# A change to a kernel

A Trainium2 kernel in raw Bass. Each change is traced through the code before it is run; then its result is given, and at the end why.

## The inputs

The reference program's inputs, by name, type and shape:

~~~text
L0_attn_x: float32 [4, 512, 256]
L0_attn_W_K: float32 [16, 128, 256]
L0_attn_W_Q: float32 [16, 128, 256]
L0_attn_W_V: float32 [16, 128, 256]
L0_attn_W_O: float32 [256, 2048]
L0_ffn_down_w: float32 [256, 128]
L0_ffn_down_b: float32 [128]
L0_ffn_up_w: float32 [128, 256]
L0_ffn_up_b: float32 [256]
L0_ffn_router_w: float32 [256, 8]
L0_ffn_router_b: float32 [8]
L0_ffn_shared_w1: float32 [128, 128]
L0_ffn_shared_b1: float32 [128]
L0_ffn_shared_w2: float32 [128, 128]
L0_ffn_shared_b2: float32 [128]
L0_ffn_core_w: float32 [256, 256]
L0_ffn_core_b: float32 [256]
L0_ffn_e0_w1: float32 [128, 128]
L0_ffn_e0_b1: float32 [128]
L0_ffn_e0_w2: float32 [128, 128]
L0_ffn_e0_b2: float32 [128]
L0_ffn_e1_w1: float32 [128, 256]
L0_ffn_e1_b1: float32 [256]
L0_ffn_e1_w2: float32 [256, 128]
L0_ffn_e1_b2: float32 [128]
L0_ffn_e2_w1: float32 [128, 384]
L0_ffn_e2_b1: float32 [384]
L0_ffn_e2_w2: float32 [384, 128]
L0_ffn_e2_b2: float32 [128]
L0_ffn_e3_w1: float32 [128, 512]
L0_ffn_e3_b1: float32 [512]
L0_ffn_e3_w2: float32 [512, 128]
L0_ffn_e3_b2: float32 [128]
L0_ffn_e4_w1: float32 [128, 128]
L0_ffn_e4_b1: float32 [128]
L0_ffn_e4_w2: float32 [128, 128]
L0_ffn_e4_b2: float32 [128]
L0_ffn_e5_w1: float32 [128, 256]
L0_ffn_e5_b1: float32 [256]
L0_ffn_e5_w2: float32 [256, 128]
L0_ffn_e5_b2: float32 [128]
L0_ffn_e6_w1: float32 [128, 384]
L0_ffn_e6_b1: float32 [384]
L0_ffn_e6_w2: float32 [384, 128]
L0_ffn_e6_b2: float32 [128]
L0_ffn_e7_w1: float32 [128, 512]
L0_ffn_e7_b1: float32 [512]
L0_ffn_e7_w2: float32 [512, 128]
L0_ffn_e7_b2: float32 [128]
L0_c: float32 [4, 256]
L0_wmod: float32 [256, 1536]
~~~

## The kernel

This version passes the check below. Parts that the changes do not touch are left out, as marked.

~~~python
from contextlib import ExitStack
import concourse.bass as bass
from concourse import mybir
F32 = mybir.dt.float32
F32R = mybir.dt.float32r
U32 = mybir.dt.uint32
ALU = mybir.AluOpType
ACT = mybir.ActivationFunctionType
AX = mybir.AxisListType
B, S, D, H, DH = 4, 512, 256, 16, 128
NU = B * H
NG = 4
HID = [128, 256, 384, 512, 128, 256, 384, 512]
NC = sum(HID) // 128
# ... lines 15 to 19 left out
EULER = 2.718281828459045
# ... lines 21 to 30 stand in the diff
S_ORDER = [(1, [0, 2]), (0, [3]), (2, [1])]
# ... lines 32 to 34 left out
def attention_plan():
    pre, mid, post = {}, {}, {}
    fill = {}
    def put(where, i, *events):
        where.setdefault(i, []).extend(events)
# ... lines 40 to 54 left out
    for b in range(2):
        fill[54 + 4 * b] = [[("st", B + b, k)] for k in range(4)]
# ... lines 57 to 62 stand in the diff
        ("ld", 2), ("h", 0, 0), ("h", 0, 1), ("wh", 1), ("ld", 3),
        ("q", 0), ("st", 1, 0), ("st", 1, 1), ("k", 0), ("wh", 2), ("ob",), ("ld", 4), ("S", 0), ("st", 1, 2), ("st", 1, 3),
# ... lines 65 to 69 left out
        for ev in events:
            if ev[0] == "wh":
                loads.setdefault(i + 1, []).append(ev[1] + 2)
    for i in range(NU - 3):
        steps = list(fill.get(i, []))
        def add(*events):
# ... lines 76 to 89 left out
        add(("z", i), *(ev for ev in pre.get(i, []) if ev[0] == "wh"), ("tr", i + 2))
        plan += [("ld", n) for n in loads.get(i, [])]
# ... lines 92 to 112 stand in the diff
    put(0, 10, ("wo", last, 1), ("wl", 3), ("nm", 6, 1))
    put(0, 11, ("dn", 1))
# ... lines 115 to 122 stand in the diff
    put(0, 20, ("dt",))
    put(1, 1, ("h2", 3, 0))
# ... lines 125 to 127 left out
    put(1, 5, ("D", 0), ("hs", 0, 0))
    put(1, 7, ("gx", 0, 0), ("hs", 0, 1))
# ... lines 130 to 142 stand in the diff
        if not first:
            put(t, 3, ("D", t))
# ... lines 145 to 148 left out
        put(t, 15 if first else 11, ("gx", t, 0), ("hs", t, 1))
# ... lines 150 to 156 stand in the diff
        m = n - LAG
        if 0 <= m < chunks and EXP_OF(m) != EXP_OF(m + 1) and EXP_OF(m) != (0, 1) or m == FIRST_ACC:
            t, e = EXP_OF(m) if m != FIRST_ACC else (0, 1)
# ... lines 160 to 166 stand in the diff
        if LAG <= n < chunks + LAG:
            plan.append(("w2", m))
        plan += at.get(divmod(n, NC + 1), [])
    plan += [("ug", B - 1, 0), ("ug", B - 1, 1), ("o", B - 1), ("up", B - 1, 0), ("up", B - 1, 1)]
    return plan
# ... lines 172 to 185 stand in the diff
    for n, ev in enumerate(plan):
        if ev[0] in MISC:
# ... lines 188 to 201 left out
    with ExitStack() as ctx:
        def sb(name, cols, dt=F32, parts=128):
            return ctx.enter_context(nc.sbuf_tensor(name, [parts, cols], dt))
        def sem(name):
            return ctx.enter_context(nc.semaphore(name))
        hh, hl = sb("hh", 4096, F32R), sb("hl", 4096, F32R)
        W = [sb("W0", 8192, F32R), sb("W1", 8192, F32R)]
        X = sb("X", 4096)
        tmp = sb("tmp", 1024)
        fb = sb("fb", 1024)
        stage = sb("stage", 2048)
# ... lines 213 to 219 stand in the diff
        mv = sb("mv", 8 + 24)
        rs = sb("rs", 16)
# ... lines 222 to 234 stand in the diff
                return att.enter_context(nc.sbuf_tensor(name, [128, cols], dt))
# ... lines 236 to 243 left out
        ur = sb("ur", 2048, F32R)
        Gr = sb("Gr", 4096, F32R)
# ... lines 246 to 254 stand in the diff
        HID_AT = PS + M[2:]
        ident = cc[:, C_ID:C_ID + 128]
        Yt = gab[:, 1024:2304]
        mask = cc[:, C_MASK:C_MASK + 512]
        s_x = [sem(f"s_x{b}") for b in range(B)]
        s_xh, s_nb = sem("s_xh"), sem("s_nb")
        s_ct, s_wm, s_wm2, s_c, s_b, s_bc, s_g, s_gb = (sem(n) for n in ("s_ct", "s_wm", "s_wm2", "s_c", "s_b", "s_bc", "s_g", "s_gb"))
# ... lines 262 to 264 left out
        mf, mh, me = sem("mf"), sem("mh"), sem("me")
# ... lines 266 to 268 left out
        s_v, s_a, s_mh = sem("s_v"), sem("s_a"), sem("s_mh")
        s_ve, s_r0, s_xn = sem("s_ve"), sem("s_r0"), sem("s_xn")
        s_le, s_ra = sem("s_le"), sem("s_ra")
        s_f1, s_gh, s_gl, s_o, s_ac = (sem(n) for n in ("s_f1", "s_gh", "s_gl", "s_o", "s_ac"))
        s_y, s_hs, s_xg, s_xl = (sem(n) for n in ("s_y", "s_hs", "s_xg", "s_xl"))
        s_g0, s_gz, s_dt, s_dc = (sem(n) for n in ("s_g0", "s_gz", "s_dt", "s_dc"))
        s_z = sem("s_z")
# ... lines 276 to 287 stand in the diff
            if n in CAST_BY_POOL:
# ... lines 289 to 291 left out
        def lo_done(eng, n):
            if n in BY_V:
                eng.wait_ge(s_wd, 1 + BY_V.index(n))
            else:
                eng.wait_ge(s_wl, n)
        def hT(b, k):
            s = slice(b * 1024 + k * 512, b * 1024 + k * 512 + 512)
            return hh[:, s], hl[:, s]
        def hTc(b, k, c):
            s = slice(b * 1024 + k * 512 + c * 128, b * 1024 + k * 512 + c * 128 + 128)
            return hh[:, s], hl[:, s]
        def wt(slot, at, n):
            return W[slot][:, at:at + n], W[slot][:, 4096 + at:4096 + at + n]
# ... lines 305 to 343 left out
        def Gs(n):
            k = (n + 2) % 5
            if k == 4:
                return G4h[:], G4l[:]
            return Gr[:, k * 1024:k * 1024 + 512], Gr[:, k * 1024 + 512:k * 1024 + 1024]
# ... lines 349 to 358 stand in the diff
            return pair[0][:, a:a + n], pair[1][:, a:a + n]
# ... lines 360 to 369 left out
        def piece_after(n):
            if n < 8:
                return None
            if n < 20:
                return ("wo", 8 * (n // 4) - 9, 1)
# ... lines 375 to 381 stand in the diff
            def load(n):
                src, _, _, w = piece(n)
                sp.dma_start(stage[:, (n % 2) * 1024:(n % 2) * 1024 + w], src).then_inc(s_st[n % 2], 16)
            def load_x(b):
                sp.dma_start(X[:, b * 1024:b * 1024 + 1024], x[:, b * 1024:b * 1024 + 1024]).then_inc(s_x[b], 16)
            for n, done in enumerate((s_x[0], s_xh)):
                sp.dma_start(X[:, 512 * n:512 * n + 512], x[:, 512 * n:512 * n + 512]).then_inc(done, 16)
# ... lines 389 to 395 left out
            for ev in plan:
                if ev[0] == "ms":
                    sp.wait_ge(mf, use[ev] + 1)
                    load_x(2)
                    load_x(3)
                elif ev[0] == "ld":
                    n = ev[1]
# ... lines 403 to 414 stand in the diff
                        sp.wait_ge(mf, use[("h2", 1, 1)] + 1)
                    else:
                        sp.wait_ge(s_ac, acc_no[divmod(i - 4, 8)[0], (i - 4) % 8 + 1] + 1)
                    row = i // 8 * 8 + ORDER[i % 8]
                    sp.dma_start(wb_at(i), scw[row:row + 1, :].broadcast_to([128, 512])).then_inc(s_wb[i % 4], 16)
# ... lines 420 to 439 left out
        def _(pool):
# ... lines 441 to 447 left out
            for ev in plan:
# ... lines 449 to 471 left out
                if ev[0] == "mh":
                    pool.wait_ge(s_gd, 32)
                    flat = scr[0].rearrange("(o b) n -> o (b n)", o=1)
                    pool.dma_start(gab[:, 0:1024], flat.broadcast_to([128, 1024])).then_inc(s_g, 16)
                if ev[0] == "acc" and ev[2] > 0 and ev not in OWN:
                    _, t, e = ev
                    i = 8 * t + e - 1
                    pool.wait_ge(s_ac, acc_no[(t, e)] + 1)
# ... lines 480 to 492 stand in the diff
                    pool.wait_ge(s_st[1], 16 * (n // 2 + 1))
                    if piece_after(n):
                        pool.wait_ge(mf, use[piece_after(n)] + 1)
                    pool.tensor_copy(wt(slot, a, w)[0], stage[:, 1024:1024 + w]).then_inc(s_w1, 1)
                if ev[0] == "wh" and ev[1] != 3 and ev[1] not in BY_V or ev[0] == "lo":
                    n = ev[1]
                    _, slot, a, w = piece(n)
                    hi, lo = wt(slot, a, w)
# ... lines 501 to 511 left out
                if ev[0] in ("q", "k") and ev[1] in ONE_PIECE:
                    o = (ev[0] == "k") * 1024
                    pool.wait_ge(me, use[ev] + 1)
                    pool.tensor_tensor(first_block[ev[0]], qk[:, o:o + 128].bitcast(F32), qk[:, o + 512:o + 640].bitcast(F32),
                                       ALU.add).then_inc(s_q0, 1)
                if ev[0] == "pt":
                    u = ev[1]
                    hi, lo = pth[u % 2], ptl[u % 2]
                    for c in range(0 if u == NU - 2 else 2):
# ... lines 521 to 526 stand in the diff
                    pool.wait_ge(mf, use[("h2", 3, 1)] + 1)
                    a, l = hT(t, k)
                    pool.wait_ge(s_xg, 2 * t + k)
                    pool.tensor_tensor(stage[:, 0:512], a.bitcast(F32), l.bitcast(F32), ALU.add).then_inc(s_hs, 1)
# ... lines 531 to 549 left out
        def _(act):
# ... lines 551 to 563 left out
            for ev in plan:
# ... lines 565 to 608 left out
                elif kind in ("q", "k", "v", "z"):
# ... lines 610 to 622 left out
                    act.copy(dst, src).then_inc(mh, 1)
                    if kind == "q" and ev[1] >= 2:
                        exps(ev[1] - 1, [0, 1])
                    if kind == "k" and ev[1] >= 2:
# ... lines 627 to 635 stand in the diff
                    for c in range(2):
                        act.copy(pt_part(pth[u % 2], c), pt_part(ptl[u % 2], c).bitcast(F32)).then_inc(s_ph, 1)
                elif kind == "dn":
                    t = ev[1]
                    act.wait_ge(mf, use[ev] + 1)
                    if t:
                        act.wait_ge(me, use[("dn", t - 1)] + 1)
                    act.activation(u_at(t)[0], bank(ev)[:], ACT.Gelu,
                                   bias=bc[:, B_DOWN:B_DOWN + 1]).then_inc(mh, 1)
                    act.activation(bank(ev)[:], bank(ev)[:], ACT.Gelu,
                                   bias=bc[:, B_DOWN:B_DOWN + 1]).then_inc(s_v, 1)
# ... lines 647 to 664 left out
        def _(pe):
            def mm3(o, lhs, rhs, start, stop, **kw):
                pe.matmul(o, lhs[0], rhs[0], start=start, stop=False, **kw)
                pe.matmul(o, lhs[0], rhs[1], start=False, stop=False, **kw)
                return pe.matmul(o, lhs[1], rhs[0], start=False, stop=stop, **kw)
# ... lines 670 to 675 left out
            for ev in plan:
# ... lines 677 to 780 left out
                elif kind == "wo":
                    _, p, c2 = ev
# ... lines 783 to 785 left out
                    for c in range(2):
                        for n in range(2):
                            h = (2 * p + n) % 4
                            ins = mm3(o[:, 256 * c:256 * c + 256], zc(2 * p + n, c2, c),
                                      wt(g % 2, 3072 + 256 * h, 256), n == 0, n == 1)
# ... lines 791 to 805 stand in the diff
                    lo_done(pe, 19)
                    pe.wait_ge(me, use[("h2", t, 1)] + 1)
                    for k in range(2):
                        ins = mm3(o[:], wt(0, F_DOWN + 128 * k, 128), hT(t, k), k == 0, k == 1)
                    ins.then_inc(mf, 1)
# ... lines 811 to 837 left out
                elif kind == "dta":
# ... lines 839 to 843 left out
                    for c in range(7 * ev[1], min(NC, 7 * ev[1] + 7)):
                        both = W[1][:].rearrange("p (a n) -> p a n", a=2)[:, :, 128 * c:128 * c + 128]
                        ins = pe.matmul(o[0:16, 0:256].rearrange("p (a n) -> p a n", a=2), g0z[:, 16 * c:16 * c + 16], both,
                                        start=(c == 0), stop=(c == NC - 1))
                    if ev[1] == 2:
# ... lines 849 to 877 stand in the diff
                    for c in range(2):
                        cx = 2 * c2 + c
                        oo = o[:, 256 * c:256 * c + 256]
# ... lines 881 to 887 stand in the diff
            chain = [0]
            s_l = ctx.enter_context(nc.semaphore("s_l"))
            def link(ins):
                chain[0] += 1
                ins.then_inc(s_l, 1)
# ... lines 893 to 965 stand in the diff
                link(v.tensor_scalar(sil[:, 16:24], sil[:, 8:16], 1.0, None, ALU.add))
                link(v.reciprocal(sil[:, 16:24], sil[:, 16:24]))
                v.tensor_tensor(sil[:, 16:24], sil[:, 16:24], sil[:, 0:8], ALU.mult).then_inc(s_sil, 1)
            xv = 0
            for ev in plan:
# ... lines 971 to 1091 left out
                elif ev == ("pt", NU - 2):
                    for c in range(2):
                        v.wait_ge(s_ph, 2 * NU - 3 + c)
                        v.tensor_tensor(pt_part(ptl[0], c), pt_part(ptl[0], c).bitcast(F32),
                                        pt_part(pth[0], c).bitcast(F32), ALU.subtract).then_inc(s_pv, 1)
                elif kind == "wo":
                    _, p, c2 = ev
                    b = unit(2 * p)[1]
                    v.wait_ge(mf, use[ev] + 1)
                    if p:
# ... lines 1102 to 1130 stand in the diff
                    z3 = g0z[:].rearrange("p (a n) -> p a n", n=16)
                    if k == 0:
                        v.wait_ge(s_g0, 1)
                        a = g0[:, 0:20].rearrange("p (a n) -> p a n", n=1)
                        ex = cc[:, C_EXM:C_EXM + 160].rearrange("p (a n) -> p a n", n=8)
                        v.tensor_tensor(gz, ex, bcast(a, [128, 20, 8]), ALU.mult).then_inc(s_d0, 1)
# ... lines 1137 to 1142 left out
                elif kind == "dta" and ev[1] == 2:
# ... lines 1144 to 1147 left out
                    v.tensor_tensor(dx, o[0:16, 128:256], dx, ALU.add).then_inc(s_dc, 1)
# ... lines 1149 to 1169 stand in the diff
                        v.wait_ge(s_pa, 8)
                        v.wait_ge(mf, use[ev] + 1)
                        v.tensor_tensor(acc_at(t), acc_at(t), bank(ev)[:], ALU.add).then_inc(me, 1)
                    else:
                        v.wait_ge(mf, use[ev] + 1)
# ... lines 1175 to 1177 left out
                elif kind == "acc" and ev not in OWN:
                    _, t, e = ev
                    n = acc_no[(t, e)]
                    v.wait_ge(s_o, n + 1)
                    if e == 0:
# ... lines 1183 to 1186 left out
                        else:
                            v.wait_ge(me, use[("D", t)] + 1)
                            v.scalar_tensor_tensor(out=acc_at(t), in0=PT[n % 2][:], scalar=0.1, in1=acc_at(t),
                                                   op0=ALU.mult, op1=ALU.add).then_inc(s_ac, 1)
                    else:
                        i = 8 * t + e - 1
                        v.wait_ge(s_wb[i % 4], 16 * (i // 4 + 1))
                        if i >= 2:
# ... lines 1195 to 1200 stand in the diff
                    v.wait_ge(s_o, n + 1)
                    v.wait_ge(s_wb[i % 4], 16 * (i // 4 + 1))
                    v.wait_ge(s_pa, i)
                    v.wait_ge(mf, use[("up", t - 1, 1)] + 1)
# ... lines 1205 to 1226 left out
                elif kind == "gx":
                    _, t, k = ev
# ... lines 1229 to 1231 left out
                    hi, lo = gx_at(t, k)
                    v.tensor_tensor(lo, stage[:, 512:1024], hi.bitcast(F32), ALU.subtract).then_inc(s_xl, 1)
                elif kind == "w1":
                    n = ev[1]
                    xv += 1
                    v.wait_ge(s_gh, n + 1)
# ... lines 1238 to 1248 stand in the diff
                        v.wait_ge(s_gb, 16)
                    fbuf = fb[:, 512 * c2:512 * c2 + 512]
                    f = fbuf.rearrange("p (a n) -> p a n", a=2)
# ... lines 1252 to 1262 stand in the diff
    from concourse.bass_utils import run_bass_kernel_spmd
    A = {k: np.asarray(v) for k, v in inputs.items()}
    f = "L0_ffn_"
    def rowsplit(w):
        k = w.shape[0] // 128
        return w.reshape(k, 128, -1).transpose(1, 0, 2).reshape(128, -1)
    def perhead(w):
        return w.reshape(4, 4, 128, 2, 128).transpose(0, 4, 3, 1, 2).reshape(4, 128, 1024)
# ... lines 1271 to 1278 stand in the diff
                           A[f + "shared_b2"][:, None]], 1)
    b2 = np.stack([A[f"{f}e{e}_b2"] for e in range(8)])
    cst = np.zeros((128, C_END), np.float32)
    cst[:, C_ID:C_ID + 128] = np.eye(128)
    cst[:, C_MASK + 384:C_MASK + 512] = np.where(np.tril(np.ones((128, 128))) > 0, 0, -1e10)
# ... lines 1284 to 1300 stand in the diff
    arrays, aps = {}, {}
# ... lines 1302 to 1305 left out
    scr = nc.dram_tensor("scr", (2, 4, 256), F32, kind="Internal").ap()
    scw = nc.dram_tensor("scw", (8 * B, 512), F32, kind="Internal").ap()
# ... lines 1308 to 1311 left out
~~~

## The check

Each version is built for the chip and then run in the instruction-level simulator with its race detector on. The run must end, and the outputs must be finite and agree with the reference within bounds. A version can fail by a data race, a semaphore race, a deadlock, NaN or inf, wrong values, a read of memory that it has not written, or a refusal by the build. The simulator fills memory that was never written with NaN and refuses most reads of bytes that still belong to an earlier tile. The race detector takes semaphore waits and drains, with what follows from them, as order. Queue order serves between TensorE's matmuls and transposes, except in the row-tile case below; on another engine it does not order a compute instruction's write after an earlier compute instruction's read, whatever the distance. It also counts as data races, when nothing orders them, two engines on one PSUM bank and 32-partition quadrant, reads included; two matmuls from different row tiles of one tiling mode into one bank and quadrant; and two Pool instructions in which different Q7 cores both read or both write the same 16 partitions, the cores being counted from each operand's start partition. A wait on an engine's compute instruction covers its earlier compute instructions. Most reads of SBUF or PSUM bytes last written under another tensor's name are refused, padding included.

## Change 1, to the kernel above

~~~diff
--- before.py
+++ after.py
@@ -21,10 +21,12 @@
 WARM = 86, 22, 8
 INV = 1.0 / float(DH) ** 0.5
 BIG = 3.0e38
-F_W1, F_DOWN, F_CORE, F_SH1, F_SH2, F_UP, F_RT = 0, 2560, 2816, 3328, 3456, 3584, 3840
+F_W1, F_DOWN, F_CORE, F_UP, F_SH1, F_SH2, F_RT = 0, 2560, 2816, 3328, 3584, 3712, 3840
+G_CORE, G_UP = F_W1, F_W1 + 512
 F_END = 3856
 W2_END = NC * 128
-C_ID, C_MASK, C_EXM, C_IOTA, C_COST, C_RB, C_ONE, C_END = 0, 128, 640, 800, 808, 816, 824, 832
+C_ID, C_MASK, C_EXM, C_IOTA, C_COST, C_RB, C_END = 0, 128, 640, 800, 808, 809, 810
+D_ONE, D_LO, D_SIGN, D_GROUP, D_END = 0, 128, 129, 130, 134
 B_DOWN, B_SH1, B_B1, B_SH2, B_END = 0, 1, 2, 22, 23
 P_OFF = [0, 128, 384, 768]
 S_AT = [(1, 0), (2, 256), (1, 128), (0, 0)]
@@ -57,6 +59,9 @@
         fill[55 + 4 * b] = [[("nm", B + b, 0)], [("nm", B + b, 1)]]
         put(mid, (56 + 4 * b, 0), ("h2", b, 0))
         put(mid, (56 + 4 * b, 1), ("h2", b, 1))
+    put(post, 20, ("rb",))
+    put(post, 55, ("rw",))
+    put(post, 57, ("r", 0))
     put(post, 60, ("wh", 20))
     plan = [("mod0",)] + [("st", 0, k) for k in range(4)] + [
         ("bs",), ("silu",), ("nb", 0), ("nm", 0, 0), ("nm", 0, 1), ("hx", 0), ("mod", 0), ("hx", 1), ("mod", 1), ("wh", 0),
@@ -92,21 +97,21 @@
         plan += [ev for group in steps for ev in group]
         plan += post.get(i, [])
     u = NU - 1
-    plan += [("S", u), ("wo", u // 2 - 2, 1), ("ex", u), ("r", 0), ("v", u // 2, 1), ("ri", u), ("r", 1), ("rs", 0, 1),
-             ("rs", 0, 2), ("pt", u - 1), ("ra", 0), ("wx", u // 2 - 2, 1), ("b1",), ("rs", 0, 3), ("rs", 0, 4),
-             ("rs", 0, 5), ("dn", 0), ("rs", 0, 6), ("z", u - 2)]
+    plan += [("S", u), ("r", 1), ("rs", 0, 1), ("rs", 0, 2), ("rs", 0, 3), ("wo", u // 2 - 2, 1), ("ex", u), ("v", u // 2, 1),
+             ("ri", u), ("ra", 0), ("rs", 0, 4), ("rs", 0, 5), ("rs", 0, 6), ("pt", u - 1), ("wx", u // 2 - 2, 1),
+             ("rs", 0, 7), ("rs", 0, 8), ("dn", 0), ("z", u - 2), ("b1",), ("rs", 0, 9), ("rs", 0, 10)]
     return plan + [("norm", u), ("ty", u), ("tr", u), ("z", u - 1), ("ld", 22)]
 def ffn_plan():
     last = NU // 2 - 1
     at = {}
     def put(t, j, *events):
         at.setdefault((t, j), []).extend(events)
-    put(0, 0, ("wh", 21), ("rs", 0, 7))
-    put(0, 1, ("wo", last - 1, 0), ("rs", 0, 8), ("rs", 0, 9))
-    put(0, 2, ("wo", last - 1, 1))
-    put(0, 3, ("pt", NU - 1), ("rs", 0, 10), ("rs", 0, 11), ("rs", 0, 12))
-    put(0, 4, ("wx", last - 1, 1), ("wh", 22), ("rs", 0, 13), ("rs", 0, 14))
-    put(0, 6, ("wt", 0), ("wl", 0), ("wl", 1), ("wl", 2), ("d0", 0))
+    put(0, 0, ("wh", 21), ("rs", 0, 11), ("rs", 0, 12))
+    put(0, 1, ("wo", last - 1, 0), ("rs", 0, 13), ("rs", 0, 14))
+    put(0, 2, ("wo", last - 1, 1), ("rs", 0, 15))
+    put(0, 3, ("pt", NU - 1), ("rs", 0, 16), ("wt", 0), ("wl", 0), ("wl", 1), ("wl", 2))
+    put(0, 4, ("wx", last - 1, 1), ("wh", 22))
+    put(0, 6, ("d0", 0))
     put(0, 7, ("z", NU - 1), ("st", 6, 0), ("st", 6, 1), ("d0", 1))
     put(0, 8, ("st", 6, 2), ("st", 6, 3), ("d0", 2))
     put(0, 9, ("wo", last, 0), ("nb", 6), ("nm", 6, 0))
@@ -115,8 +120,7 @@
     put(0, 12, ("h2", 2, 0))
     put(0, 14, ("h2", 2, 1), ("st", 7, 0))
     put(0, 15, ("st", 7, 1), ("st", 7, 2))
-    put(0, 13, ("rw", 1))
-    put(0, 16, ("wt", 1), ("st", 7, 3))
+    put(0, 16, ("st", 7, 3))
     put(0, 17, ("nb", 7), ("dta", 0), ("dta", 1))
     put(0, 18, ("nm", 7, 0), ("dta", 2))
     put(0, 19, ("nm", 7, 1))
@@ -130,13 +134,11 @@
     put(1, 9, ("gx", 0, 1))
     put(1, 6, ("r", 2))
     put(1, 8, ("r", 3))
-    put(1, 9, ("rs", 1, 1), ("rs", 1, 2))
+    put(1, 9, ("rs", 1, 1), ("rs", 1, 2), ("rs", 1, 3))
     put(1, 12, ("ra", 1))
-    for k, j in enumerate((14, 14, 14, 15, 15, 15, 15, 17, 17, 17, 18, 18), 3):
+    for k, j in enumerate((14, 14, 14, 15, 15, 15, 15, 17, 17, 17, 18, 18, 19), 4):
         put(1, j, ("rs", 1, k))
-    put(2, 0, ("wt", 2))
-    put(2, 12, ("rw", 3))
-    put(2, 19, ("wt", 3))
+    put(1, 20, ("wt", 1))
     for t in range(1, B):
         first = t == 1
         put(t, 0, ("xb", t - 1))
@@ -150,7 +152,10 @@
         put(t, 18 if first else 14, ("gx", t, 1))
         if t == 2:
             put(t, 17, ("dn", t + 1))
-    put(B - 1, 16, ("xb", B - 1))
+    put(B - 1, 4, ("xb", B - 1))
+    put(B - 1, 10, ("gw", 0))
+    put(B - 1, 12, ("gw", 1))
+    put(B - 1, 15, ("gw", 2))
     chunks = B * (NC + 1)
     plan, later = [], []
     for n in range(chunks + LAG + 1):
@@ -160,7 +165,7 @@
             plan.append(("acc", t, e))
             if e and 8 * t + e + 3 < 8 * B:
                 later.append(8 * t + e + 3)
-        while later and ("wt", later[0] // 8) in plan and ("wl", 3) in plan:
+        while later and ("wt", later[0] // 16) in plan and ("wl", 3) in plan:
             plan.append(("wl", later.pop(0)))
         if n < chunks:
             plan.append(("w1", n))
@@ -172,14 +177,14 @@
 def EXP_OF(n):
     t, j = divmod(n, NC + 1)
     return t, (0 if j == 0 else 1 + PLACE[j - 1])
-MISC = {"h": True, "q": True, "k": True, "v": True, "z": True, "wo": False, "h2": True, "r": False,
-        "dn": True, "up": False, "wt": False, "D": False, "mg": False, "ms": False, "dt": False}
+MISC = {"h": True, "q": True, "k": True, "v": True, "z": True, "wo": False, "h2": True, "r": True,
+        "dn": True, "up": False, "D": False, "mg": False, "ms": False, "dt": False}
 BY_V = (0, 22)
 CAST_BY_POOL = (1, 21)
 ACT_NM = ((0, 1), (1, 0), (1, 1), (6, 0), (6, 1), (7, 0), (7, 1))
 NB_AT = {0: 1, 1: 2, 6: 3, 7: 4}
 OWN = [("acc", B - 1, 8)]
-def build(nc, x, ct, wmod, wat, wfa, wfb, cst, bcol, b2, ub, cb, out, scr, scw):
+def build(nc, x, ct, wmod, wat, wfa, wfb, cst, dcs, bcol, b2, ub, cb, out, scr, scw):
     attention = attention_plan()
     plan = attention + ffn_plan()
     use, rd, last_of, bank_no, used_before = {}, {}, {}, {}, {}
@@ -213,7 +218,8 @@
         cc = sb("cc", C_END)
         gab = sb("gab", 1024 + 1280)
         bc = sb("bc", B_END)
-        bx, rows_r = sb("bx", 128, parts=48), sb("rows", 1024, F32R, parts=96)
+        bx = sb("bx", 128, parts=48)
+        dc = sb("dc", D_END)
         oub = sb("oub", 256)
         modt = sb("modt", 32)
         sil = sb("sil", 24)
@@ -222,13 +228,14 @@
         sm = sb("sm", 4)
         nb = sb("nb", 4)
         ri = sb("ri", 4)
-        wg = sb("wg", 128)
+        small = sb("small", 40)
         rt = sb("rt", 256)
-        ebase = sb("ebase", 32)
+        ebase = sb("ebase", 8)
+        rb, tt, wr = sb("rb", 256), sb("tt", 256), sb("wr", 32, F32R)
+        wx, wT0 = sb("wx", 256, F32R), sb("wT0", 256, F32R)
         g0 = sb("g0", 20 + 160)
         sb("spare", 8)
         Dz = sb("Dz", 128, mybir.dt.bfloat16)
-        Dm = sb("Dm", 128, F32R, parts=96)
         g0z = sb("g0z", 320, F32R)
         with ExitStack() as att:
             def sa(name, cols, dt=F32):
@@ -246,9 +253,10 @@
         G4h = sb("G4h", 512, F32R)
         gob = sb("gob", 256)
         ol, oh = sb("ol", 512, F32R), sb("oh", 512, F32R)
-        wgw, G4l = sb("wgw", 512, F32R), sb("G4l", 512, F32R)
+        Dm, G4l = sb("Dm", 512, F32R), sb("G4l", 512, F32R)
         prod = sb("prod", 1024)
         gxh, gxl = sb("gxh", 2048, F32R), sb("gxl", 2048, F32R)
+        wT = wT0, sb("wT1", 256, F32R)
         PS = [ctx.enter_context(nc.psum_tensor(f"S{n}", [128, 512], F32)) for n in range(3)]
         PT = [ctx.enter_context(nc.psum_tensor(f"T{n}", [128, 512], F32)) for n in range(2)]
         M = [ctx.enter_context(nc.psum_tensor(f"M{n}", [128, 512], F32)) for n in range(3)]
@@ -276,12 +284,13 @@
         s_xb = sem("s_xb")
         s_id = sem("s_id")
         s_ri, s_P3, s_rt, s_st_ = sem("s_ri"), sem("s_P3"), sem("s_rt"), sem("s_st_")
-        s_ob, s_d0 = sem("s_ob"), sem("s_d0")
+        s_ob, s_d0, s_rb, s_dd, s_rw, s_wr = (sem(n) for n in ("s_ob", "s_d0", "s_rb", "s_dd", "s_rw", "s_wr"))
         s_q0 = sem("s_q0")
         s_pa, s_oc = sem("s_pa"), sem("s_oc")
+        s_gw, s_gwh, s_gwl = sem("s_gw"), sem("s_gwh"), sem("s_gwl")
         s_ws = [sem(f"s_ws{t}") for t in range(B)]
         s_wb = [sem(f"s_wb{n}") for n in range(4)]
-        s_fin, s_out, s_rb = sem("s_fin"), sem("s_out"), sem("s_rb")
+        s_fin, s_out = sem("s_fin"), sem("s_out")
         def bank(ev):
             return (M + PT)[bank_no[ev]]
         def hi_done(eng, n):
@@ -349,10 +358,6 @@
         def wb_at(i):
             o = (i % 4 > 1) * 512
             return (gab if i % 4 in (0, 3) else tmp)[:, o:o + 512]
-        def wT(t):
-            return rows_r[0:96, (t % 2) * 512:512 + (t % 2) * 512]
-        def wF(t):
-            return fb[0:8, 0:512]
         def xn_at(ev):
             return stage[:, 0:1024] if ev[:2] in (("h2", 2), ("h2", 3)) else tmp[:]
         def lane(pair, a, n):
@@ -375,7 +380,9 @@
             return (("q", NU - 1), ("k", NU - 1), ("v", NU // 2 - 1, 1))[n - 20]
         tmp_read = [use[("h", b, 1)] + 1 for b in range(B)] + [use[("h2", b, 1)] + 1 for b in range(B)]
         def rt_done(p, k):
-            return 15 * p + k
+            return 16 * p + k
+        def group(b, h):
+            return 2 * (b % 2) + h
         block = ctx.enter_context(nc.Block())
         @block.sync
         def _(sp):
@@ -403,12 +410,16 @@
                     lo_done(sp, n - 2)
                     load(n)
                 elif ev[0] == "wt":
-                    t = ev[1]
-                    sp.wait_ge(me, use[ev] + 1)
-                    sp.dma_start(scw[8 * t:8 * t + 8, :], wF(t)).then_inc(s_ws[t], 16)
+                    p = ev[1]
+                    sp.wait_ge(s_rt, rt_done(p, 16))
+                    for t in (2 * p, 2 * p + 1):
+                        for h in range(2):
+                            q = 32 * group(t, h)
+                            sp.dma_start(scw[8 * t:8 * t + 8, 256 * h:256 * h + 256],
+                                         tt[q + 24:q + 32, :]).then_inc(s_ws[t], 16)
                 elif ev[0] == "wl":
                     i = ev[1]
-                    sp.wait_ge(s_ws[i // 8], 16)
+                    sp.wait_ge(s_ws[i // 8], 32)
                     if i in (0, 3):
                         sp.wait_ge(me, use[("wo", NU // 2 - 5 + 4 * (i == 3), 1)] + 1)
                     elif i < 3:
@@ -480,13 +491,24 @@
                     pool.wait_ge(s_pa, i) if i else None
                     pool.tensor_tensor(acc_at(t), acc_at(t), prod[:, (i % 2) * 512:(i % 2) * 512 + 512],
                                        ALU.add).then_inc(s_pa, 1)
-                if ev[0] == "rs" and ev[2] == 9:
-                    pool.wait_ge(s_rt, rt_done(ev[1], 9))
-                    pool.tensor_tensor(wg[:, 80:88], ebase[:, 0:8], wg[:, 72:80], ALU.pow).then_inc(s_le, 1)
-                if ev[0] == "ob":
-                    rb, co = cc[:, C_RB:C_RB + 8], cc[:, C_COST:C_COST + 8]
+                if ev[0] == "rs" and ev[2] == 10:
+                    pool.wait_ge(s_rt, rt_done(ev[1], 10))
+                    pool.tensor_tensor(small[:, 16:24], ebase[:], small[:, 8:16], ALU.pow).then_inc(s_le, 1)
+                if ev[0] == "wt":
+                    p = ev[1]
+                    pool.wait_ge(s_rt, rt_done(p, 16))
+                    pool.tensor_copy(wT[p][:], tt[:]).then_inc(s_wr, 1)
+                if ev[0] == "rw":
+                    both = W[0][:].rearrange("p (a n) -> p a n", a=2)[:, :, F_RT:F_RT + 16]
+                    lo_done(pool, 19)
+                    pool.tensor_copy(wr[:].rearrange("p (k a n) -> p k a n", k=2, a=2),
+                                     both.rearrange("p a (k n) -> p k a n", k=2)).then_inc(s_rw, 1)
+                if ev[0] == "rb":
+                    pool.dma_start(dc[:], dcs).then_inc(s_dd, 16)
+                    pool.memset(rb[:], 0).then_inc(s_rb, 1)
                     pool.wait_ge(s_c, 16)
-                    pool.tensor_tensor(rb, rb, co, ALU.subtract).then_inc(s_rb, 1)
+                    pool.tensor_tensor(cc[0:16, C_RB:C_RB + 1], cc[0:16, C_RB:C_RB + 1], cc[0:16, C_COST:C_COST + 1],
+                                       ALU.subtract).then_inc(s_rb, 1)
                 if ev[0] == "wh" and ev[1] in CAST_BY_POOL:
                     n = ev[1]
                     _, slot, a, w = piece(n)
@@ -521,6 +543,19 @@
                         pool.wait_ge(s_ph, 2 * u + c + 1)
                         pool.tensor_tensor(pt_part(lo, c), pt_part(lo, c).bitcast(F32), pt_part(hi, c).bitcast(F32),
                                            ALU.subtract).then_inc(s_pl, 1)
+                if ev[0] == "gw" and ev[1] < 2:
+                    both = W[0][:].rearrange("p (a n) -> p a n", a=2)[:, :, F_CORE:F_CORE + 768]
+                    g = gab[:, 1792:2048].rearrange("p (a n) -> p a n", a=1)
+                    f = fb[:, 0:768]
+                    if ev[1] == 0:
+                        pool.wait_ge(s_fin, 2 * (B - 1))
+                        lo_done(pool, 19)
+                        pool.tensor_tensor(f, both[:, 0].bitcast(F32), both[:, 1].bitcast(F32), ALU.add).then_inc(s_gw, 1)
+                    else:
+                        f = f.rearrange("p (a n) -> p a n", a=3)
+                        pool.wait_ge(s_gw, 1)
+                        pool.wait_ge(s_gb, 16)
+                        pool.tensor_tensor(f, f, g.broadcast_to([128, 3, 256]), ALU.mult).then_inc(s_gw, 1)
                 if ev[0] == "hs":
                     _, t, k = ev
                     pool.wait_ge(me, use[("h2", t, 1)] + 1)
@@ -627,9 +662,25 @@
                         exps(ev[1] - 1, [2])
                 elif kind == "ex" or ev == ("S", 0):
                     exps(ev[1], [0, 1, 2])
+                elif ev == ("gw", 2):
+                    act.wait_ge(s_gw, 2)
+                    act.wait_ge(s_f1, (B - 1) * (NC + 1) + 7)
+                    act.copy(wt(0, F_W1, 768)[0], fb[:, 0:768]).then_inc(s_gwh, 1)
                 elif kind == "ra":
-                    act.wait_ge(s_rt, rt_done(ev[1], 2))
+                    act.wait_ge(s_rt, rt_done(ev[1], 3))
                     act.activation(rt[:, 128:192], rt[:, 64:128], ACT.Exp).then_inc(s_ra, 1)
+                elif kind == "r":
+                    b = ev[1]
+                    act.wait_ge(mf, use[ev] + 1)
+                    if b == 0:
+                        act.wait_ge(s_rb, 2)
+                    elif b == 2:
+                        act.wait_ge(me, use[("dt",)] + 1)
+                    for h in range(2):
+                        q = 32 * group(b, h)
+                        ins = act.activation(rb[q:q + 16, :], bank(ev)[0:16, 256 * h:256 * h + 256], ACT.Identity,
+                                             bias=cc[0:16, C_RB:C_RB + 1])
+                    ins.then_inc(mh, 1)
                 elif kind == "pt":
                     u = ev[1]
                     act.wait_ge(s_pt[u % 2], 64 * (u // 2 + 1))
@@ -791,15 +842,12 @@
                     ins.then_inc(mf, 1)
                 elif kind == "r":
                     b = ev[1]
-                    lo_done(pe, 19)
+                    pe.wait_ge(s_rw, 1)
                     pe.wait_ge(me, use[("h2", b, 1)] + 1)
-                    both = W[0][:].rearrange("p (a n) -> p a n", a=2)
-                    for c in range(4):
-                        oo = o[:, 16 * c:16 * c + 16].rearrange("p (a n) -> p a n", a=2)
-                        for k in range(2):
-                            l, w = hTc(b, k, c), both[:, :, F_RT + 8 * k:F_RT + 8 * k + 8]
-                            pe.matmul(oo, l[0], w, start=(k == 0), stop=False)
-                            ins = pe.matmul(oo, l[1], w, start=False, stop=(k == 1))
+                    for k in range(2):
+                        w = wr[:, 16 * k:16 * k + 16]
+                        pe.matmul(o[0:16, :], w, hT(b, k)[0], start=(k == 0), stop=False)
+                        ins = pe.matmul(o[0:16, :], w, hT(b, k)[1], start=False, stop=(k == 1))
                     ins.then_inc(mf, 1)
                 elif kind == "dn":
                     t = ev[1]
@@ -849,29 +897,27 @@
                         ins.then_inc(s_dt, 1)
                 elif kind == "dt":
                     pe.wait_ge(s_dc, 1)
-                    pe.matmul(o[0:8, 256:384], cc[0:48, C_ONE:C_ONE + 8], bx[:], start=True, stop=True).then_inc(mf, 1)
-                elif kind == "wt":
-                    t = ev[1]
-                    pe.wait_ge(s_rt, rt_done(t // 2, 14 + t % 2))
-                    for c in range(4):
-                        ins = pe.matmul(o[0:96, 128 * c:128 * c + 128], wgw[:, 96 * c:96 * c + 96],
-                                        wgw[:, 384:512], start=True, stop=True)
-                    ins.then_inc(mf, 1)
+                    pe.wait_ge(s_dd, 16)
+                    pe.matmul(o[:, 256:384], dc[0:48, D_ONE:D_ONE + 128], bx[:], start=True, stop=True).then_inc(mf, 1)
                 elif kind == "D":
                     t = ev[1]
-                    pe.wait_ge(me, use[("wt", t)] + 1)
+                    pe.wait_ge(s_wr, t // 2 + 1)
                     pe.wait_ge(me, use[("dt",)] + 1)
-                    pe.matmul(o[:], Dm[:], wT(t), start=True, stop=True).then_inc(mf, 1)
+                    for h in range(2):
+                        q = 128 * group(t, h)
+                        ins = pe.matmul(o[:, 256 * h:256 * h + 256], Dm[:, q:q + 128], wT[t // 2][:], start=True, stop=True)
+                    ins.then_inc(mf, 1)
                 elif kind == "ug":
                     _, t, c2 = ev
                     o = bank(("up", t, c2))
                     pe.wait_ge(me, use[used_before[("up", t, c2)]] + 1)
                     pe.wait_ge(s_xl, 2 * t + 2)
+                    pe.wait_ge(s_gwl, 1)
                     for c in range(2):
                         cx = 2 * c2 + c
                         for k in range(2):
                             mm3(o[:, 256 * c:256 * c + 256], lane(gx_at(t, k), 128 * cx, 128),
-                                wt(0, F_CORE + 256 * k, 256), c == 0 and k == 0, False)
+                                wt(0, G_CORE + 256 * k, 256), c == 0 and k == 0, False)
                 elif kind == "up":
                     _, t, c2 = ev
                     pe.wait_ge(s_xl, 2 * t + 2)
@@ -881,7 +927,8 @@
                         for k in range(2 if t < B - 1 else 0):
                             mm3(oo, lane(gx_at(t, k), 128 * cx, 128), wt(0, F_CORE + 256 * k, 256), k == 0, False)
                         pe.wait_ge(s_oc, t + 1 + (c2 if t == B - 1 else 0))
-                        ins = mm3(oo, lane((oh, ol), 128 * cx, 128), wt(0, F_UP, 256), False, c == 1 or t < B - 1)
+                        w = wt(0, F_UP if t < B - 1 else G_UP, 256)
+                        ins = mm3(oo, lane((oh, ol), 128 * cx, 128), w, False, c == 1 or t < B - 1)
                     ins.then_inc(mf, 1)
         @block.vector
         def _(v):
@@ -893,73 +940,62 @@
                 v.wait_ge(s_l, chain[0])
             def bcast(ap, shape):
                 return ap.broadcast_to(shape)
-            def weights(b):
-                w4 = wg[:, 32 * b:32 * b + 32].rearrange("p (c a n) -> p c a n", c=4, a=1)
-                o4 = wgw[:, 0:384].rearrange("p (c a n) -> p c a n", c=4, a=3)
-                if b:
-                    v.wait_ge(mf, use[("wt", b - 1)] + 1)
-                link(v.tensor_copy(o4[:, :, 0:2, 0:8], w4.broadcast_to([128, 4, 2, 8])))
-                return v.tensor_tensor(o4[:, :, 2:3, 0:8], w4, o4[:, :, 0:1, 0:8].bitcast(F32), ALU.subtract)
-            def logits(ev):
-                b = ev[1]
-                l3 = rt[:, 32 * (b % 2):32 * (b % 2) + 32].rearrange("p (a n) -> p a n", n=8)
-                rb = cc[:, C_RB:C_RB + 8].rearrange("p (a n) -> p a n", a=1)
-                v.wait_ge(mf, use[ev] + 1)
-                if b == 0:
-                    v.wait_ge(s_rb, 1)
-                if b >= 2:
-                    v.wait_ge(s_rt, rt_done(0, 15))
-                o = bank(ev)[:, 0:64].rearrange("p (a n) -> p a n", a=4)
-                link(v.tensor_tensor(l3, o[:, :, 0:8], bcast(rb, [128, 4, 8]), ALU.add))
-                v.tensor_tensor(l3, l3, o[:, :, 8:16], ALU.add).then_inc(me, 1)
             def router(p, k):
                 n = 8
                 L, e0, pr, tops = (rt[:, 64 * a:64 * a + 64] for a in range(4))
                 ix = e0.bitcast(U32)
-                mx, df, ee, ga_, gb_ = (wg[:, a:a + 8] for a in (64, 72, 80, 88, 96))
+                mx, df, ee, ga_, gb_ = (small[:, 8 * a:8 * a + 8] for a in range(5))
                 L3, e3, pr3 = (a.rearrange("p (a n) -> p a n", n=8) for a in (L, e0, pr))
                 io4 = bcast(cc[:, C_IOTA:C_IOTA + 8].rearrange("p (a n) -> p a n", a=1), [128, n, 8])
                 top = [tops[:, 8 * c:8 + 8 * c] for c in range(n)]
                 def per(ap):
                     return bcast(ap.rearrange("p (a n) -> p a n", n=1), [128, n, 8])
                 if k == 1:
+                    v.wait_ge(me, use[("r", 2 * p + 1)] + 1)
+                    t3 = tt[:].rearrange("p (a n) -> p a n", n=32)
+                    return v.tensor_tensor(L3, t3[:, :, 0:8], t3[:, :, 8:16], ALU.add)
+                if k == 2:
                     return v.tensor_reduce(mx, L3, AX.X, ALU.max)
-                if k == 2:
+                if k == 3:
                     return v.tensor_tensor(e3, L3, per(mx), ALU.subtract)
-                if k == 3:
+                if k == 4:
                     v.wait_ge(s_ra, p + 1)
                     return v.tensor_reduce(mx, pr3, AX.X, ALU.add)
-                if k == 4:
+                if k == 5:
                     return v.reciprocal(mx, mx)
-                if k == 5:
+                if k == 6:
                     return v.tensor_tensor(pr3, pr3, per(mx), ALU.mult)
-                if k == 6:
+                if k == 7:
                     for c in range(n):
                         ins = v.max(top[c], pr[:, 8 * c:8 * c + 8])
                     return ins
-                if k == 7:
+                if k == 8:
                     for c in range(n):
                         ins = v.max_index(ix[:, 8 * c:8 * c + 8], top[c], pr[:, 8 * c:8 * c + 8])
                     return ins
-                if k == 8:
+                if k == 9:
                     return v.tensor_copy(L, ix)
-                if k == 9:
+                if k == 10:
                     return v.tensor_tensor(df, tops[:, 1:8 * n:8], tops[:, 0:8 * n:8], ALU.subtract)
-                if k == 10:
+                if k == 11:
                     v.wait_ge(s_le, p + 1)
                     return v.tensor_scalar(ga_, ee, 1.0, None, ALU.add)
-                if k == 11:
+                if k == 12:
                     return v.reciprocal(ga_, ga_)
-                if k == 12:
+                if k == 13:
                     v.tensor_tensor(e3, io4, per(L[:, 0:8 * n:8]), ALU.is_equal)
                     v.tensor_tensor(pr3, io4, per(L[:, 1:8 * n:8]), ALU.is_equal)
                     return v.tensor_tensor(gb_, ga_, ee, ALU.mult)
-                if k == 13:
+                if k == 14:
                     v.tensor_tensor(e3, e3, per(ga_), ALU.mult)
                     return v.tensor_tensor(pr3, pr3, per(gb_), ALU.mult)
-                w = wg[:, 64 * p:64 * p + 64]
-                link(v.tensor_tensor(w.rearrange("p (a n) -> p a n", n=8), e3, pr3, ALU.add))
-                return weights(2 * p)
+                w4 = wx[:].rearrange("p (c a n) -> p c a n", c=n, a=4)
+                if k == 15:
+                    full = w4[:, :, 3:4].bitcast(F32)
+                    link(v.tensor_tensor(wx[:].bitcast(F32).rearrange("p (c n) -> p c n", c=n)[:, :, 24:32], e3, pr3, ALU.add))
+                    link(v.tensor_copy(w4[:, :, 0:2], full.broadcast_to([128, n, 2, 8])))
+                    return v.tensor_tensor(w4[:, :, 2:3], full, w4[:, :, 0:1].bitcast(F32), ALU.subtract)
+                return v.transpose(tt[:], wx[:].bitcast(F32))
             def silu():
                 v.wait_ge(s_ct, 16)
                 v.wait_ge(s_sil, 1)
@@ -1102,29 +1138,22 @@
                         v.wait_ge(s_y, 2 * p + c2 - 1)
                     if p == 0:
                         v.wait_ge(s_g, 16)
-                    if p == NU // 2 - 1:
-                        v.wait_ge(s_ws[0], 16)
                     ga = gab[:, b * 256:b * 256 + 256].rearrange("p (a n) -> p a n", a=1)
                     v.tensor_tensor(fb[:, c2 * 512:c2 * 512 + 512].rearrange("p (a n) -> p a n", a=2),
                                     bank(ev)[:].rearrange("p (a n) -> p a n", a=2), bcast(ga, [128, 2, 256]),
                                     ALU.mult).then_inc(me, 1)
                 elif kind == "r":
-                    logits(ev)
+                    b = ev[1]
+                    q = 64 * (b % 2)
+                    v.wait_ge(mh, rd[ev] + 1)
+                    if b == 2:
+                        v.wait_ge(me, use[("dt",)] + 1)
+                    v.transpose(tt[q:q + 64, :], rb[q:q + 64, :]).then_inc(me, 1)
                 elif kind == "rs":
-                    p, k = ev[1:]
-                    if (p, k) == (0, 10):
-                        v.tensor_scalar(wgw[:, 0:384], cc[:, 0:384], 0.0, None, ALU.mult)
-                        v.tensor_scalar(Dm[:], cc[0:96, 0:128], 0.0, None, ALU.mult)
-                        link(v.tensor_copy(wgw[:, 384:512], ident))
-                    if k > 1:
-                        v.wait_ge(s_rt, rt_done(p, k - 1))
-                    else:
-                        v.wait_ge(me, use[("r", 2 * p)] + 1)
-                        v.wait_ge(me, use[("r", 2 * p + 1)] + 1)
+                    _, p, k = ev
+                    if (p, k) != (0, 1):
+                        v.wait_ge(s_rt, rt_done(p, k) - 1)
                     router(p, k).then_inc(s_rt, 1)
-                elif kind == "rw":
-                    v.wait_ge(s_rt, rt_done(ev[1] // 2, 14))
-                    weights(ev[1]).then_inc(s_rt, 1)
                 elif kind == "d0":
                     k = ev[1]
                     gz = g0[:, 20:180].rearrange("p (a n) -> p a n", n=8)
@@ -1149,21 +1178,18 @@
                 elif kind == "dt":
                     o = bank(ev)
                     v.wait_ge(mf, use[ev] + 1)
-                    link(v.tensor_copy(Dm[0:8, :], o[0:8, 256:384]))
-                    v.tensor_copy(Dm[64:72, :], o[0:8, 256:384])
-                    v.tensor_tensor(Dm[32:40, :], o[0:8, 256:384], Dm[0:8, :].bitcast(F32), ALU.subtract).then_inc(me, 1)
-                elif kind == "wt":
-                    v.wait_ge(mf, use[ev] + 1)
-                    if ev[1] == 0:
-                        v.wait_ge(s_y, 2 * (NU // 2 - 2) + 1)
-                    else:
-                        v.wait_ge(s_ws[ev[1] - 1], 16)
-                    if ev[1] >= 2:
-                        v.wait_ge(mf, use[("D", ev[1] - 2)] + 1)
-                        v.wait_ge(s_fin, 2 * ev[1] - 3)
-                    o = bank(ev)
-                    link(v.tensor_copy(wT(ev[1]), o[0:96, :]))
-                    v.tensor_tensor(wF(ev[1]), o[0:8, :], wT(ev[1])[64:72, :].bitcast(F32), ALU.add).then_inc(me, 1)
+                    hi, lo, all4 = tt[:, 0:128].bitcast(F32R), tt[:, 128:256], rb[:, 0:128]
+                    v.wait_ge(s_ws[0], 32)
+                    v.wait_ge(s_ws[1], 32)
+                    v.wait_ge(s_wr, 1)
+                    v.tensor_copy(hi, o[:, 256:384])
+                    link(v.tensor_scalar(lo, o[:, 256:384], dc[:, D_LO:D_LO + 1], None, ALU.mult))
+                    link(v.scalar_tensor_tensor(out=all4, in0=hi.bitcast(F32), scalar=dc[:, D_SIGN:D_SIGN + 1], in1=lo,
+                                                op0=ALU.mult, op1=ALU.add))
+                    own = dc[:, D_GROUP:D_GROUP + 4].rearrange("p (a n) -> p a n", n=1)
+                    v.tensor_tensor(Dm[:].rearrange("p (a n) -> p a n", a=4),
+                                    bcast(all4.rearrange("p (a n) -> p a n", a=1), [128, 4, 128]),
+                                    bcast(own, [128, 4, 128]), ALU.mult).then_inc(me, 1)
                 elif kind == "D":
                     t = ev[1]
                     if t == 0:
@@ -1195,6 +1221,10 @@
                             v.wait_ge(s_pa, i - 1)
                         v.tensor_tensor(prod[:, (i % 2) * 512:(i % 2) * 512 + 512], PT[n % 2][:], wb_at(i),
                                         ALU.mult).then_inc(s_ac, 1)
+                elif ev == ("gw", 2):
+                    hi, lo = wt(0, F_W1, 768)
+                    v.wait_ge(s_gwh, 1)
+                    v.tensor_tensor(lo, fb[:, 0:768], hi.bitcast(F32), ALU.subtract).then_inc(s_gwl, 1)
                 elif kind == "o" and ev[1] == B - 1:
                     t, i = B - 1, 8 * B - 1
                     n = acc_no[OWN[0][1:]]
@@ -1238,11 +1268,15 @@
                     v.wait_ge(s_v, xv)
                     hi, lo = Gs(n)
                     v.tensor_tensor(lo, HID_AT[n % 4][:], hi.bitcast(F32), ALU.subtract).then_inc(s_gl, 1)
+                elif kind == "up" and ev[1] == B - 1:
+                    _, t, c2 = ev
+                    y = X[:, t * 1024 + c2 * 512:t * 1024 + c2 * 512 + 512]
+                    v.wait_ge(s_xb, 2 * t + 2)
+                    v.wait_ge(mf, use[ev] + 1)
+                    v.tensor_tensor(y, bank(ev)[:], y, ALU.add).then_inc(s_fin, 1)
                 elif kind == "up":
                     _, t, c2 = ev
                     v.wait_ge(mf, use[ev] + 1)
-                    if c2 == 0 and t < B - 1:
-                        v.wait_ge(s_ws[t + 1], 16)
                     if t:
                         v.wait_ge(s_fin, 2 * t - 1 + c2)
                     elif c2 == 0:
@@ -1252,11 +1286,6 @@
                     g = gab[:, 1024 + t * 256:1280 + t * 256].rearrange("p (a n) -> p a n", a=1)
                     v.tensor_tensor(f, bank(ev)[:].rearrange("p (a n) -> p a n", a=2), bcast(g, [128, 2, 256]),
                                     ALU.mult).then_inc(me, 1)
-                    if t == B - 1:
-                        v.wait_ge(me, use[ev] + 1)
-                        v.wait_ge(s_xb, 2 * t + 2)
-                        y = X[:, t * 1024 + c2 * 512:t * 1024 + c2 * 512 + 512]
-                        v.tensor_tensor(y, y, fbuf, ALU.add).then_inc(s_fin, 1)
 def kernel(**inputs):
     import numpy as np
     import concourse.bacc as bacc
@@ -1271,8 +1300,8 @@
     wo = A["L0_attn_W_O"].reshape(256, 4, 4, 128).transpose(1, 3, 2, 0).reshape(4, 128, 1024)
     wat = np.concatenate([perhead(A["L0_attn_W_Q"]), perhead(A["L0_attn_W_K"]), perhead(A["L0_attn_W_V"]), wo], 2)
     wfa = np.concatenate([A[f"{f}e{e}_w1"] for e in ORDER] +
-                         [rowsplit(A[f + "down_w"]), rowsplit(A[f + "core_w"]), A[f + "shared_w1"],
-                          A[f + "shared_w2"], A[f + "up_w"], rowsplit(A[f + "router_w"])], 1)
+                         [rowsplit(A[f + "down_w"]), rowsplit(A[f + "core_w"]), A[f + "up_w"],
+                          A[f + "shared_w1"], A[f + "shared_w2"], rowsplit(A[f + "router_w"])], 1)
     wfb = np.concatenate([rowsplit(A[f"{f}e{e}_w2"]) for e in ORDER], 1)
     b1 = np.concatenate([A[f"{f}e{e}_b1"].reshape(-1, 128).T for e in ORDER], 1)
     bcol = np.concatenate([A[f + "down_b"][:, None], A[f + "shared_b1"][:, None], b1,
@@ -1284,17 +1313,24 @@
     for c, n in enumerate(PLACE):
         cst[:, C_EXM + 8 * c:C_EXM + 8 * c + 8] = np.arange(8) != ORDER[n]
     cst[:, C_IOTA:C_IOTA + 8] = np.arange(8)
-    cst[:, C_COST:C_COST + 8] = np.float32(1e-7) * (np.array(HID, np.float32) * 256)
-    cst[0:8, C_ONE:C_ONE + 8] = 1
-    cst[32:48, C_ONE:C_ONE + 8] = np.tile(np.eye(8), (2, 1))
-    cst[:, C_RB:C_RB + 8] = A[f + "router_b"][None]
+    cst[0:8, C_COST] = np.float32(1e-7) * (np.array(HID, np.float32) * 256)
+    cst[0:8, C_RB] = A[f + "router_b"]
+    dcs = np.zeros((128, D_END), np.float32)
+    for q in range(4):
+        for r in range(3):
+            a = 32 * q + 8 * r
+            dcs[0:8, a:a + 8] = 1
+            dcs[32:48, a:a + 8] = np.tile(np.eye(8), (2, 1))
+            dcs[a:a + 8, D_LO] = r == 1
+            dcs[a:a + 8, D_SIGN] = -1 if r == 1 else 1
+            dcs[a:a + 8, D_GROUP + q] = 1
     wm = A["L0_wmod"]
     wm = np.concatenate([wm[:, 0:768], wm[:, 1280:1536], wm[:, 768:1280]], 1)
     ins = {
         "x": rowsplit(A["L0_attn_x"].reshape(2048, 256)),
         "ct": rowsplit(np.ascontiguousarray(A["L0_c"].T)),
         "wmod": np.concatenate([rowsplit(wm[:, 0:512]), rowsplit(wm[:, 512:])], 1),
-        "wat": wat, "wfa": wfa, "wfb": wfb, "cst": cst, "bcol": bcol, "b2": b2,
+        "wat": wat, "wfa": wfa, "wfb": wfb, "cst": cst, "dcs": dcs, "bcol": bcol, "b2": b2,
         "ub": A[f + "up_b"][None], "cb": A[f + "core_b"][None],
     }
     nc = bacc.Bacc("TRN2", target_bir_lowering=False, num_devices=1)
~~~

### Trace

1. Hunks in order.
 - Constants: F_UP moves beside F_CORE; G_CORE/G_UP alias F_W1; C_ONE goes; D_* columns appear.
 - Attention plan: `rb` at 20, `rw` at 55, `r` 0 at 57, `r` 1 and the `rs` steps in the tail.
 - FFN plan: 16 `rs` steps per pair, one `wt` per pair, `gw` 0..2, `xb` 3 at (3,4), `wl` gated by `later[0] // 16`.
 - MISC: `r` True, `wt` dropped.
 - Buffers: dc, small, rb, tt, wr, wx, wT0, wT1, Dm of 512 columns; rows, wgw and wg go.
 - Semaphores: s_dd, s_rw, s_wr, s_gw, s_gwh, s_gwl.
 - SP: four scw stores per pair. Pool: pow, `wt`, `rw`, `rb`, `gw`. ACT: `gw` 2 and `r`. PE: `r`, `dt`, `D`, `ug`, `up`. DVE: router, `r`, `dt`, `gw`, last `up`. Host: wfa order, cst, dcs.

2. Layout. F_CORE 2816+512=3328=F_UP, +256=3584=F_SH1, +128=3712, +128=3840=F_RT. The wfa order down, core, up, sh1, sh2, router agrees. The gated copy spans 768 columns: core at 0..511, up at 512..767, matching G_CORE and G_UP.

3. Router matmul. `wr` per k is [hi 8 | lo 8]; the rearranges give 2·2·8=32 columns. PE writes o[0:16, 0:512], 2 KiB, one bank, start only at k=0, four matmuls. The last has stop. Rows 0..7 carry hi weights, 8..15 lo. The bias cc[0:16, C_RB] is set in rows 0..7 and zero in 8..15, and cost likewise, so the later sum of `t3[:, :, 0:8]` and `8:16` adds the bias once.

4. Is rb written where DVE reads it? Pool's `memset(rb[:], 0)` covers all partitions, and ACT at b=0 waits s_rb 2, which needs both increments. ACT writes rb[q:q+16] with q=0,32 for b=0 and 64,96 for b=1. DVE reads rb[64*(b%2) : +64] after `wait_ge(mh, rd[ev] + 1)`; `then_inc(mh,1)` sits on the second activation. Rows 16..31 hold zeros, or after `dt` finite products in columns 0..127. They land in tt columns 16..31 of each block, which nobody uses.

5. Transposes. The Trainium skill's VectorE page says the DVE transpose works in independent 32×32 blocks. Block j of group q puts token 32j+c on partition q+c, experts along columns: `t3` is [128, 8, 32], as used. The backward transpose takes wx [128, 8×32]; row q+col, column 32j+c is the weight of that token. Rows 24..31 are full fp32, so `tt[q + 24:q + 32, :]` is 8×256 and fits scw[8t:8t+8, 256h:+256].

6. Router chain, p=0. k=1 waits for `me` of r 1; k=2..16 wait rt_done-1 = k-1. For p=1, k=1 waits 16. ACT's exp waits 3, k=4 waits s_ra. Pool pow waits 10, k=11 waits s_le. Columns: mx 0..7, df 8..15, ee 16..23, ga 24..31, gb 32..39, inside 40; Pool uses 16:24 and 8:16, the same. The `rs` tuple after k=3 has 13 entries, k=4..16. At k=15 the first add is linked, the copy linked, then the lo subtraction. All 32 columns of each chunk are written before k=16 reads wx.

7. tt reuse. Readers of the p=0 result are the DMAs and Pool's copy. `dt` overwrites tt after s_ws[0]≥32, s_ws[1]≥32, s_wr≥1. Two stores per t give 32, the full total, so no partial count can meet the wait. r 2 waits `me` of dt on both ACT and DVE before touching rb and tt; r 3 is in its own rows, behind r 2 in the same queues. Its old readers are behind dt as well.

8. `dt` data. PE needs dc by s_dd 16; o[:, 256:384] gets all 128 partitions. DVE's hi copy is unlinked, but the linked lo instruction follows and its wait covers the earlier one. Group rows: r=0 hi, r=1 -hi+o = lo, r=2 hi, rows 24..31 zero through zero sign. They meet wT rows hi, hi, lo, full: the three products, with full masked out. Group q keeps only its rows through D_GROUP. dt's `all4` overwrites rb after the transposes of r 0/r 1, which rs 1's `me` wait covered.

9. `D`. Two start=True matmuls on one bank: the second clears bits of the first half but, by the Trainium skill's PSUM page, no data, and neither half accumulates further. Waits: s_wr t//2+1 and me of dt. t=0,1 use wT0; t=2 (at (2,3)) needs s_wr 2 from Pool's `wt` 1 at (1,20).

10. Removed `wt` bank work. PE, DVE and MISC all drop it, so mf and me numbers stay aligned. The fb waits on s_ws guarded the old wF in fb; that writer is gone. `r` True adds one mh per event, which ACT gives. The final `up` no longer increments me; the two are the last plan events, with DVE reading banks directly after mf. No later printed wait needs those counts.

11. `wl`. i=0..15 needs ("wt",0), i=16 onward ("wt",1). i=16 is queued at acc (1,5) and released after (1,20); its consumer is acc (2,1). No cycle appears: `wt` 1 depends on r 2, r 3 and the chain, none on wb row 16.

12. Gated weights. Does gw overwrite live W1 columns? ACT waits s_f1 ≥ 3·21+7=70; w1 numbers 63..69 are shared plus chunks 0..5, the columns 0..767 exactly, if s_f1 counts w1 as its use suggests (incrementer left out). DVE's lo follows s_gwh, and PE `ug` waits s_gwl. Pool's fb writes follow s_fin 6, all earlier fb consumers. The gate gab[:,1792:2048] is t=3's slice, under s_gb 16. F_CORE through F_UP are only read.

13. Could Pool block itself? gw 0 at (3,10) needs s_fin 6, and rw at 55 needs piece 19's lo; the positions of ("up",2,·) and ("wh",19) are left out. wo 23, which frees the region for pieces 16..19, belongs to units 46 and 47, so a cast before 55 is feasible. These remain open, not found faulty.

14. Last `up`: bank already gated, y = bank + X after s_xb 8; ug and up use G_* only when t=3. DVE s_fin increments 7 and 8 depend through s_gwl on Pool's wait at 6, so they cannot feed it.

15. Space. Before the attention scope: -22-1024+134-88-24+1056-128 = -96 words; FFN side +256, net +160 words, 640 bytes. The total cannot be formed. Dm and wT1 are written whole before PE reads them. Legality: ACT outputs start at 0/32/64/96, Pool touches no PSUM, and the new DVE operands start in matching quadrants.

16. Weighing. No printed line yields a fault. The riskiest new access is dt's and r 2's reuse of tt and rb, closed by `v.wait_ge(s_ws[1], 32)`, `v.wait_ge(s_wr, 1)` and the `me` waits on dt. Residual risk is in the unseen plan positions for Pool. The forecast is a pass.

Verdict before the run: it passes the check (chance of passing: 77 in 100).

### Result

The version passed the check.

## Why change 1 passed

A near version read memory that it had not written, or went out of bounds:

~~~text
RuntimeError: Attempt to read data for sbuf tensor rb (id: 30) accessed memory that's partially uninitialized
~~~

From that version to this one:

~~~diff
--- before.py
+++ after.py
@@ -506,4 +506,5 @@
                 if ev[0] == "rb":
                     pool.dma_start(dc[:], dcs).then_inc(s_dd, 16)
+                    pool.memset(rb[:], 0).then_inc(s_rb, 1)
                     pool.wait_ge(s_c, 16)
                     pool.tensor_tensor(cc[0:16, C_RB:C_RB + 1], cc[0:16, C_RB:C_RB + 1], cc[0:16, C_COST:C_COST + 1],
@@ -673,5 +674,5 @@
                     act.wait_ge(mf, use[ev] + 1)
                     if b == 0:
-                        act.wait_ge(s_rb, 1)
+                        act.wait_ge(s_rb, 2)
                     elif b == 2:
                         act.wait_ge(me, use[("dt",)] + 1)
~~~

The place most easily broken is the padding inside `rb`. For each `r` event ACT writes only `rb[q:q + 16, :]`: partitions 0..15 and 32..47 for b=0, and 64..79 and 96..111 for b=1. DVE then reads 64 whole partitions with `v.transpose(tt[q:q + 64, :], rb[q:q + 64, :])`. At b=0 partitions 16..31 and 48..63 come from no activation. Only `pool.memset(rb[:], 0).then_inc(s_rb, 1)` gives them a first value.

The near version lacks that memset and waits `act.wait_ge(s_rb, 1)`. Its message names `rb` as "partially uninitialized". The message names no instruction; the reader is likely the transpose of `("r", 0)`, the first read of `rb`. The deciding rule comes from the check and the message: most reads of unwritten bytes are refused, padding included.

The order also holds. Both Pool increments are needed to reach `act.wait_ge(s_rb, 2)`, and DVE waits on ACT through `mh`, so the memset precedes the activations and the transposes.

The padding lands in columns 16..31 of each 32-column block of `tt`, while the router reads only `t3[:, :, 0:8]` and `t3[:, :, 8:16]`. Missing zeros would therefore not reach the result by the printed code (not run on a chip).

The trace in hindsight. The forecast was right. Step 4 decided it: it set 16-partition writes against the 64-partition transpose and closed the gap with the memset and `s_rb` 2. Step 16 ranked the reuse of `tt` and `rb` as riskier, but the near version's run points to step 4's place. Recounted: 16 router steps per pair, 13 entries for k=4..16, `s_f1` at 3·21+7=70, net space 160 words or 640 bytes. Step 12 (who increments `s_f1`) and step 13 (positions of the unseen Pool events) rested on left-out lines. The pass settles for the simulator step 13's doubt about a hang and step 15's about space.

To carry over. When an activation fills 16 rows of each 32-row block and a transpose then reads whole blocks, check that something writes the other 16 rows first and that the reader's chain of waits includes that write.
